# A change to a kernel

A Trainium2 kernel in raw Bass. Each change is traced through the code before it is run; then its result is given, and at the end why.

## The inputs

From the reference program:

~~~python
kernel_name = 'mk_prb_d4_jaxref_r8_2ae51d'
~~~

The reference program's inputs, by name, type and shape:

~~~text
L0_attn_x: float32 [16, 256, 128]
L0_attn_log_A: float32 [128, 64]
L0_attn_B_param: float32 [128, 64]
L0_attn_C_param: float32 [128, 64]
L0_attn_D_param: float32 [128]
L0_attn_log_dt: float32 [128]
L0_attn_ln_gamma: float32 [128]
L0_attn_ln_beta: float32 [128]
L0_attn_W_out: float32 [128, 128]
L0_attn_b_out: float32 [128]
L0_ffn_ln_scale: float32 [128]
L0_ffn_ln_bias: float32 [128]
L0_ffn_gate_w: float32 [8, 128]
L0_ffn_Wg: float32 [8, 128, 256]
L0_ffn_Wu: float32 [8, 128, 256]
L0_ffn_Wd: float32 [8, 256, 128]
L0_ffn_sWg: float32 [128, 256]
L0_ffn_sWu: float32 [128, 256]
L0_ffn_sWd: float32 [256, 128]
L1_attn_Wq: float32 [128, 128]
L1_attn_Wk: float32 [128, 128]
L1_attn_Wv: float32 [128, 128]
L1_attn_Wo: float32 [128, 128]
L1_attn_bo: float32 [128]
L1_ffn_w_gate: int32 [384, 128]
L1_ffn_w_up: int32 [384, 128]
L1_ffn_w_down: int32 [128, 384]
L2_attn_Wq: float32 [128, 128]
L2_attn_bq: float32 [128]
L2_attn_Wk: float32 [128, 128]
L2_attn_bk: float32 [128]
L2_attn_Wv: float32 [128, 128]
L2_attn_bv: float32 [128]
L2_attn_Wo: float32 [128, 128]
L2_attn_bo: float32 [128]
L2_ffn_w1_w: float32 [512, 128]
L2_ffn_w1_s: float32 [512]
L2_ffn_w2_w: float32 [512, 128]
L2_ffn_w2_s: float32 [512]
L2_ffn_h1_w: float32 [512, 512]
L2_ffn_h1_s: float32 [512]
L2_ffn_h2_w: float32 [512, 512]
L2_ffn_h2_s: float32 [512]
L2_ffn_w3_w: float32 [128, 512]
L2_ffn_w3_s: float32 [128]
L3_attn_Wq: float32 [128, 128]
L3_attn_Wk: float32 [128, 128]
L3_attn_Wv: float32 [128, 128]
L3_attn_Wo: float32 [128, 128]
L3_ffn_cn_w1: float32 [128, 128]
L3_ffn_cn_b1: float32 [128]
L3_ffn_cn_w2: float32 [128, 64]
L3_ffn_cn_b2: float32 [64]
L3_ffn_cn_w3: float32 [64, 32]
L3_ffn_cn_b3: float32 [32]
L3_ffn_cn_w4: float32 [32, 1]
L3_ffn_cn_b4: float32 [1]
L3_ffn_gc_w1: float32 [128, 64]
L3_ffn_gc_b1: float32 [64]
L3_ffn_gc_w2: float32 [64, 32]
L3_ffn_gc_b2: float32 [32]
L3_ffn_gc_w3: float32 [32, 1]
L3_ffn_gc_b3: float32 [1]
L3_ffn_adaptive_range: float32 [1]
~~~

## The kernel

This version passes the check below. Parts that the changes do not touch are left out, as marked.

~~~python
from contextlib import ExitStack
import concourse.bass as bass
from concourse import mybir
F32 = mybir.dt.float32
F16 = mybir.dt.float16
I32 = mybir.dt.int32
ALU = mybir.AluOpType
ACT = mybir.ActivationFunctionType
AX = mybir.AxisListType
P = 128
BATCH, SEQ, DM = 16, 256, 128
TILES = BATCH * SEQ // P
CHUNK = 512
NCH = BATCH * SEQ // CHUNK
TPC = CHUNK // P
NST = 64
NE = 8
INTER = 256
IT = INTER // P
# ... lines 20 to 25 stand in the diff
def spread(ap, dims):
    return bass.AP(tensor=ap.tensor, offset=ap.offset, ap=[list(ap.ap[0])] + dims)
class Program:
    def __init__(self, nc, ctx, dram, out):
        self.nc, self.ctx, self.dram, self.out = nc, ctx, dram, out
        self.stage_sems = ExitStack()
        self.used = []
    def sem(self, name):
        s = self.stage_sems.enter_context(self.nc.semaphore(name))
        self.used.append(s)
        return s
# ... lines 37 to 44 left out
        self.retired = []
    def sb(self, name, shape, dt=F32, ctx=None):
# ... lines 47 to 53 stand in the diff
    with nc.Block() as block:
        @block.gpsimd
        def _(pool):
            for count, name in enumerate(split):
                pool.tensor_copy(k.w_hi[name][:], k.w[name][:]).then_inc(hi_made, 1)
            for count, name in enumerate(split):
                pool.wait_ge(hi_made, count + 1)
                pool.tensor_tensor(k.w_lo[name][:], k.w[name][:], k.w_hi[name][:], ALU.subtract)
# ... lines 62 to 69 stand in the diff
            for t in range(TILES):
                if t >= 8:
                    dve.wait_ge(turned, t - 7)
                dve.tensor_scalar(z[:, t % 8, :], k.x[:, t, :], mv[:, t, 0:1], rstd[:, t:t + 1],
# ... lines 74 to 80 stand in the diff
                act.activation(k.xT[:, c * CHUNK:(c + 1) * CHUNK], k.ps[:, c % 2, :], ACT.Copy).then_inc(copied, 1)
        @block.tensor
        def _(pe):
            for t in range(TILES):
# ... lines 85 to 87 left out
                pe.transpose(k.ps[:, t // 4 % 2, t % 4 * P:t % 4 * P + P], z[:, t % 8, :], k.ident[:]).then_inc(turned, 1)
# ... lines 89 to 91 left out
QT = TILES // XQ
PAIRS, N_EX = (NE + 1) * IT, NE + 1
# ... lines 94 to 99 stand in the diff
    k.w_hi, k.w_lo = {}, {}
    k.late0 = [late for layer, late in k.late.items() if 0 < layer < UPTO]
    sb = lambda name, shape, dt=F32: k.sb(name, shape, dt, ctx=ctx)
    shared = sb("gate_up_then_toeplitz", [P, 2 * (NE + 1) * INTER])
    wg = {n: shared[:, m * (NE + 1) * INTER:(m + 1) * (NE + 1) * INTER].rearrange("p (e i) -> p e i", i=INTER)
          for m, n in enumerate("gu")}
    w_hi = {n: sb(f"w_hi_{n}", [P, NE + 1, INTER], F16) for n in "gu"}
    w_lo = {n: sb(f"w_lo_{n}", [P, NE + 1, INTER], F16) for n in "gu"}
    wd = sb("w_Wd", [P, NE + 1, IT, DM])
    w_out, gate = sb("w_W_out", [P, DM]), sb("w_gate", [P, NE])
    ffn_scale, ffn_bias, log_dt = (sb(f"w_{n}", [P, 1]) for n in ("ffn_scale", "ffn_bias", "log_dt"))
    gamma, beta, b_out = (sb(f"w_{n}", [P, DM]) for n in ("gamma", "beta", "b_out"))
    log_A, B, C = (sb(f"w_{n}", [P, NST]) for n in ("log_A", "B", "C"))
# ... lines 113 to 116 left out
    dt, ea, nr, cb = sb("ssm_dt", [P, 1]), sb("ssm_ea", [P, NST]), sb("ssm_nr", [P, NST]), sb("ssm_cb", [P, NST])
    rate_T = sb("ssm_rate_T", [P, 2, P // 2])
    powers = sb("ssm_powers", [P, 2, P // 2, KD])
    kn = sb("ssm_k", [P, 2, SEQ])
# ... lines 121 to 127 stand in the diff
    red, inv = sb("gate_red", [P, TILES]), sb("gate_inv", [P, TILES])
    weight = sb("gate_weight", [P, TILES, NE])
    toe = shared[:, 0:2 * CH * SEQ].rearrange("p (m c t) -> p m c t", m=2, c=CH)
    ysb = sb("conv_ysb", [P, 2, 2, SEQ])
    yc = sb("conv_chunk", [P, 2, CHUNK])
    sg, h = sb("ex_sg", [P, 2, CHUNK]), sb("ex_h_sb", [P, 3, IT, CHUNK])
# ... lines 134 to 140 stand in the diff
    v2_done, std2_done, s2_done = k.sem("second_v"), k.sem("second_s"), k.sem("second_r")
    ea_done, step = k.sem("ssm_pre"), k.sem("ssm_step")
    rate_mm, rate_copied, arg_ready, exp_done = k.sem("ssm_rate_mm"), k.sem("ssm_rate"), k.sem("ssm_arg"), k.sem("ssm_exp")
    factors_ready, k_mm, k_copied = k.sem("ssm_factors"), k.sem("ssm_mm"), k.sem("ssm_k_copied")
    k_stored, zero_set, rows_set = k.sem("ssm_stored"), k.sem("ssm_zeroed"), k.sem("stacked_rows_set")
    prepared, logits_done = k.sem("gate_prepared"), k.sem("gate_logits")
    chain, exped = k.sem("gate_chain"), k.sem("gate_exp")
    x_plus, w_hi_done, w_lo_done = k.sem("x_plus"), k.sem("w_hi"), k.sem("w_lo")
# ... lines 149 to 152 left out
    yc_in, o_mm, o_added = [k.sem(f"out_in{m}") for m in range(2)], k.sem("out_mm"), k.sem("out_added")
    gate_mm, up_mm, sg_ready, h_ready = k.sem("ex_gate"), k.sem("ex_up"), k.sem("ex_silu"), k.sem("ex_h")
# ... lines 155 to 160 stand in the diff
    KB = (KERNEL, LOGITS)
    rates = k.ps[:, KERNEL, SEQ:SEQ + P].rearrange("p (s c) -> p s c", s=2)
# ... lines 163 to 168 left out
    with nc.Block() as block:
        @block.sync
        def _(sp):
            xs = d["L0_attn_x"].rearrange("b (h p) d -> p (b h) d", p=P)
            def column(dst, src, sem):
                sp.dma_start(dst[:], src.rearrange("(p a) -> p a", a=1)).then_inc(sem, 16)
            def everywhere(dst, src, sem):
                sp.dma_start(dst[:], bass.AP(tensor=src.tensor, offset=src.offset, ap=[[0, P], [1, DM]])).then_inc(sem, 16)
# ... lines 177 to 196 stand in the diff
            for e in range(NE):
                sp.dma_start(wd[:, e], d["L0_ffn_Wd"][e].rearrange("(t p) d -> p t d", p=P)).then_inc(wd_in, 16)
            sp.dma_start(wd[:, NE], d["L0_ffn_sWd"].rearrange("(t p) d -> p t d", p=P)).then_inc(wd_in, 16)
            sp.dma_start(w_out[:], d["W_outT"]).then_inc(wout_in, 16)
            sp.wait_ge(zero_set, 1)
            sp.dma_start(k.kpad[:, SEQ:KPAD], zero[:]).then_inc(k_stored, 16)
            sp.wait_ge(k_copied, 2)
            for j in range(4):
                dst = bass.AP(tensor=k.kpad.tensor, offset=j * KPAD, ap=[[KD, KD], [4 * KPAD, 2 * KD], [1, KD]])
                sp.dma_start(dst, kn[32 * j:32 * j + KD].rearrange("p h (c b) -> p (h c) b", b=KD)).then_inc(k_stored, 16)
            sp.wait_ge(k_stored, 80)
            def toeplitz(s):
                if s >= 2:
                    sp.wait_ge(c_mm, s - 1)
                src = bass.AP(tensor=k.kpad.tensor, offset=s * CH * KPAD, ap=[[1, P], [KPAD, CH], [1, SEQ]])
                sp.dma_start(toe[:, s % 2], src).then_inc(t_in[s % 2], 16)
            def store_y(s):
                sp.wait_ge(y_copied, s + 1)
                for j in range(4):
                    sp.dma_start(yv[s, j], ysb[32 * j:32 * j + BATCH, s % 2]).then_inc(y_stored[s % 2], 16)
            toeplitz(0)
            toeplitz(1)
            for s in range(STEPS):
# ... lines 220 to 241 stand in the diff
            sp.wait_ge(rows_set, 96)
        @block.gpsimd
        def _(pool):
            pool.memset(k.ident[:], 0.0).then_inc(const, 1)
# ... lines 246 to 249 left out
            pool.iota(order_i[:], pattern=[[-1, NE]], base=NE, channel_multiplier=0).then_inc(const, 1)
            pool.wait_ge(const, 5)
            for m in (k.ident, k.ident16):
                pool.affine_select(out=m[:], in_=m[:], compare_op=ALU.not_equal, fill=1.0, base=0,
                                   pattern=[[-1, P]], channel_multiplier=1).then_inc(ident_made, 1)
# ... lines 255 to 262 stand in the diff
            pool.wait_ge(const, 8)
            pool.affine_select(out=k.mask_qk[:], in_=k.mask_qk[:], compare_op=ALU.is_ge, fill=MASKED,
                               base=0, pattern=[[0, 4], [-1, P]], channel_multiplier=1)
            def split_x(c):
                at = slice(c * CHUNK, (c + 1) * CHUNK)
                pool.wait_ge(xT_ready, c + 1)
# ... lines 269 to 288 left out
            for c in range(1, NCH):
                residual(c)
                if c + 1 < NCH:
                    split_x(c + 1)
        @block.scalar
        def _(act):
# ... lines 295 to 300 stand in the diff
                act.activation(std[:, q * QT:q * QT + QT], mv[:, q * QT:q * QT + QT, 1], ACT.Sqrt,
                               bias=k.eps[:, 0:1]).then_inc(std_done, 1)
# ... lines 303 to 318 stand in the diff
            act.activation(pr[:], pr[:], ACT.Exp).then_inc(exped, 1)
            act.wait_ge(arg_ready, 2)
            act.activation(powers[:], powers[:], ACT.Exp).then_inc(exp_done, 1)
            for n in range(NCH * PAIRS):
                act.wait_ge(gate_mm, n + 1)
# ... lines 324 to 353 stand in the diff
                for c in range(64):
                    j, c4 = c % 4, c // 4
                    for half in range(2):
                        at = slice(64 * half, 64 * half + 64)
# ... lines 358 to 363 stand in the diff
                        row = (half * 4 + j) * KD
                        ins = pe.matmul(o, at_zero[:], d_row[:, row:row + KD], start=False, stop=True,
                                        skip_group_check=True)
                ins.then_inc(k_mm, 1)
            def product(bank, n, e, it, c):
                at = slice(c * CHUNK, (c + 1) * CHUNK)
                hi, lo = (part[n][:, e, it * P:it * P + P] for part in (w_hi, w_lo))
# ... lines 371 to 408 left out
            def project_out(c):
# ... lines 410 to 414 left out
                for t in range(TPC):
                    ins = pe.matmul(k.ps[:, CB[c % 2], t * P:t * P + P], yc[:, c % 2, t * P:t * P + P], w_out[:],
                                    start=True, stop=True)
                ins.then_inc(o_mm, 1)
# ... lines 419 to 428 stand in the diff
                    convolve(conv_step(ge))
                if out_chunk(ge) is not None:
                    if out_chunk(ge) == 0:
                        pe.wait_ge(wout_in, 16)
# ... lines 433 to 435 left out
        def _(dve):
            dve.memset(k.ps[:], 0.0)
            def statistics(q):
# ... lines 439 to 442 left out
                for t in range(q * QT, q * QT + QT):
                    dve.bn_aggr(mv[:, t, :], st[:, t, :]).then_inc(aggr_done, 1)
            def normalize(q):
                dve.wait_ge(std_done, q + 1)
                dve.reciprocal(rstd[:, q * QT:q * QT + QT], std[:, q * QT:q * QT + QT]).then_inc(rstd_done, 1)
                dve.wait_ge(rstd_done, q + 1)
# ... lines 449 to 475 stand in the diff
                n_chain += 1
                ins.then_inc(chain, 1)
                dve.wait_ge(chain, n_chain)
            def rows(a):
                return a[:].unsqueeze(2).to_broadcast([P, TILES, NE])
# ... lines 481 to 564 left out
            stats_at = {max((c + 1) * N_EX + 2, WOUT_AT + 2 + c): c for c in range(NCH - 1)}
            def next_statistics(c):
# ... lines 567 to 573 stand in the diff
                if ge == 0:
                    kernel_factors()
# ... lines 576 to 581 stand in the diff
                    second_norm(ge - 2)
                if ge >= 2 and (ge - 2) % N_EX == 0:
                    dve.wait_ge(x_plus, 2 * ((ge - 2) // N_EX) + 2)
# ... lines 585 to 593 left out
            add(NCH * N_EX - 2, NCH * N_EX)
# ... lines 595 to 606 stand in the diff
        self.kbl = [k.sb(f"{tag}_kbl{m}", [P, NG, 4, SEQ], F16, ctx=ctx) for m in range(2)]
        self.va = [k.sb(f"{tag}_va{m}", [P, 2, HEADS, 32], ctx=ctx) for m in range(2)]
    def load_scores(self, sp, b, m):
        src = self.qs[sl(b, 1)].rearrange("b (g c) r t -> (b c r) g t", g=NG)
        k_src = self.ks[sl(b, 1)].rearrange("b (g c) r t -> (b c r) g t", g=NG)
        sp.dma_start(self.qst[m][:], src).then_inc(self.s_in[m], 16)
        for q in range(4):
# ... lines 614 to 642 stand in the diff
            def project(c):
                xc = k.xT[:, c * CHUNK:(c + 1) * CHUNK]
                pe.wait_ge(xT_ready, c + 1)
                for n, (bank, w) in enumerate(((Q_B[c % 2], wq), (K_B[c % 2], wk))):
# ... lines 647 to 655 left out
            for c in range(NCH):
                if c >= 2:
                    pe.wait_ge(xT_ready, c - 1)
                for t in range(c * TPC, c * TPC + TPC):
                    pe.wait_ge(z_ready, t + 1)
                    pe.transpose(k.ps[:, T_B[c % 2], t % TPC * P:t % TPC * P + P], z_of(t), k.ident[:]).then_inc(turned, 1)
                if c:
                    project(c - 1)
# ... lines 664 to 670 stand in the diff
                    act.wait_ge(qk_mm, c * 2 + n + 1)
                    if c >= HB:
                        act.wait_ge(stored[c % HB], c // HB * 96)
                    act.activation(hi[:, c % HB, n, :], k.ps[:, bank, :], ACT.Copy).then_inc(hi_done, 1)
                act.wait_ge(v_mm, c + 1)
                act.activation(k.v[:, c * TPC:c * TPC + TPC, :], k.ps[:, V_B[c % 2], :].rearrange("p (t c) -> p t c", c=P),
                               ACT.Copy).then_inc(v_done, 1)
            for c in range(NCH):
                act.wait_ge(turned, c * TPC + TPC)
                act.activation(k.xT[:, c * CHUNK:(c + 1) * CHUNK], k.ps[:, T_B[c % 2], :], ACT.Copy).then_inc(xT_ready, 1)
                if c:
                    evacuate(c - 1)
# ... lines 683 to 690 stand in the diff
            def normalize(c):
                for t in range(c * TPC, c * TPC + TPC):
                    if z_out is None and t >= 8:
                        dve.wait_ge(turned, t - 7)
                    dve.tensor_scalar(z_of(t), k.x[:, t, :], mv[:, t, 0:1], rstd[:, t:t + 1],
                                      ALU.subtract, ALU.mult).then_inc(z_ready, 1)
            def low_parts(c):
                for n, bank in enumerate((Q_B[c % 2], K_B[c % 2])):
                    dve.wait_ge(hi_done, c * 2 + n + 1)
                    if c >= HB:
                        dve.wait_ge(stored[c % HB], c // HB * 96)
                    dve.tensor_tensor(lo[:, c % HB, n, :], k.ps[:, bank, :], hi[:, c % HB, n, :],
                                      ALU.subtract).then_inc(lo_done, 1)
            for c in range(NCH):
# ... lines 705 to 729 stand in the diff
    scale = 1.0 / float(HD) ** 0.5
    BLK = [(0, 0), (1, 0), (1, 1)]
    s_in, v_set, blk_set = at.s_in, at.v_set, at.blk_set
    qst, kst, qbl, kbl, va = at.qst, at.kst, at.qbl, at.kbl, at.va
# ... lines 734 to 741 left out
    back_copied, o_mm, x_added = k.sem(f"{tag}_bc"), k.sem(f"{tag}_o"), k.sem(f"{tag}_xa")
    S_B, T_B, PV_B, CT_B, MISC_B = (0, 1), (2, 3), (4, 5), 6, 7
    with ExitStack() as st, nc.Block() as block:
# ... lines 745 to 755 left out
        def steps(engine, step):
# ... lines 757 to 760 left out
            with engine.Fori(0, BATCH // 2 - 2) as j:
                step((j + 2, 0), (j + 1, 1), (j + 1, 0), (j, 1))
                step((j + 2, 1), (j + 2, 0), (j + 1, 1), (j + 1, 0))
            for s in range(BATCH, BATCH + 3):
# ... lines 765 to 770 stand in the diff
                at.load_scores(sp, b, m)
# ... lines 772 to 782 left out
            def step(new, mid, old, done):
# ... lines 784 to 794 left out
        def _(pool):
# ... lines 796 to 811 left out
            def step(new, mid, old, done):
# ... lines 813 to 847 left out
            def values(batch, g):
                h, m = batch
                pe.wait_ge(p_ready, 2 + b_of(batch) * 12 + g * 3 + 3)
                pe.wait_ge(p_masked, b_of(batch) * 8 + g * 2 + 2)
                pe.wait_ge(cx_ready, b_of(batch) * NG + g + 1)
                for j in range(4):
                    o = k.ps[32 * j:32 * j + 32, PV_B[g % 2], 0:SEQ]
                    pe.matmul(o, va[m][:, 0, 4 * g + j, :], p0[:, g, j, :], start=True, stop=False)
                    ins = pe.matmul(o[:, P:SEQ], va[m][:, 1, 4 * g + j, :], p1[:, g, j, :], start=False, stop=True)
                ins.then_inc(pv_mm, 1)
# ... lines 858 to 921 left out
        def _(act):
            act.sem_inc(p_ready, 2)
            act.sem_inc(back_copied, 1)
            def step(new, mid, old, done):
# ... lines 926 to 931 left out
                for g in range(NG):
# ... lines 933 to 937 left out
                    if old is not None:
                        b = b_of(old)
                        for n, (qt, kt) in enumerate(BLK):
# ... lines 941 to 943 left out
                            dst = p0[:, g, :, qt * P:qt * P + P] if kt == 0 else p1[:, g, :, :]
# ... lines 945 to 948 left out
        def _(dve):
# ... lines 950 to 978 left out
            def step(new, mid, old, done):
# ... lines 980 to 995 left out
                if done is not None:
# ... lines 997 to 1001 left out
                    dve.tensor_tensor(xs, xs, k.ps[:, CT_B, 0:SEQ].rearrange("p (t c) -> p t c", c=P),
                                      ALU.add).then_inc(x_added, 1)
# ... lines 1004 to 1006 left out
def ffn1(k):
# ... lines 1008 to 1014 stand in the diff
        wg, wu = k.sb("f1_wg", [P, HID1], ctx=st), k.sb("f1_wu", [P, HID1], ctx=st)
# ... lines 1016 to 1061 left out
        def _(dve):
# ... lines 1063 to 1071 left out
            def down(c):
                i = c[0] * 2 + c[1]
                dve.wait_ge(down_mm, i + 1)
                xs = k.x[:, sl(i * TPC, TPC), :]
                dve.tensor_tensor(xs, xs, k.ps[:, 6 + c[1], :].rearrange("p (t c) -> p t c", c=P),
# ... lines 1077 to 1083 stand in the diff
WIN = 3
def layer2_body(k):
    nc, w = k.nc, k.w
    prep = k.sem("l2_prep")
    q_mm, copied, pj_ready, s_mm = k.sem("w_qkv"), k.sem("w_copied"), k.sem("w_pj"), k.sem("w_s")
    m_cp, mx_step, d_ready, e_ready = k.sem("w_m"), k.sem("w_mx"), k.sem("w_d"), k.sem("w_e")
# ... lines 1090 to 1096 stand in the diff
    with ExitStack() as st, nc.Block() as block:
        h1 = k.sb("f2_h1", [P, KT2, CHUNK], ctx=st)
        h2 = k.sb("f2_h2", [P, KT2, CHUNK], ctx=st)
# ... lines 1100 to 1130 left out
        def _(pe):
# ... lines 1132 to 1136 left out
            with pe.Fori(0, NCH // 2) as pair:
                for i in (pair * 2, pair * 2 + 1):
                    at = sl(i * CHUNK, CHUNK)
                    def product(bank, name, t):
                        hi, lo = (part[name][:, t * P:t * P + P] for part in (k.w_hi, k.w_lo))
# ... lines 1142 to 1218 left out
        def _(dve):
# ... lines 1220 to 1225 left out
            with dve.Fori(0, NCH // 2) as pair:
                for i in (pair * 2, pair * 2 + 1):
# ... lines 1228 to 1265 left out
                    dve.wait_ge(d_mm, 1 + i + 1)
                    xs = k.x[:, sl(i * TPC, TPC), :]
                    dve.tensor_tensor(xs, xs, k.ps[:, OUT_B, :].rearrange("p (t c) -> p t c", c=P),
# ... lines 1269 to 1275 stand in the diff
        weight(c, "a2" + n, [P, DM], d[f"a2{n}T"])
    for n in "qkv":
        column(c, "a2b" + n, d["L2_attn_b" + n])
# ... lines 1279 to 1292 left out
        for part, name in ((k.w_hi, "hi"), (k.w_lo, "lo")):
# ... lines 1294 to 1340 left out
def coupling(k, beta, z):
    nc, w = k.nc, k.w
    G = range(GROUPS)
# ... lines 1344 to 1347 left out
    factor, turned = [k.sem(f"c_factor{g}") for g in G], [k.sem(f"c_twisted{g}") for g in G]
    out_ready, x_plus = [k.sem(f"c_out{g}") for g in G], [k.sem(f"c_xplus{g}") for g in G]
    x_final, stored = k.sem("c_x_final"), k.sem("out_stored")
    HT = GT // 2
    LAST = CYCLES - 1
    with ExitStack() as st, nc.Block() as block:
# ... lines 1354 to 1478 left out
        def _(sp):
            dst = k.out.rearrange("b (h p) d -> p (b h) d", p=P)
# ... lines 1481 to 1497 left out
def layer3(k):
    w, beta = k.w, k.beta
    loads_arrived(k, 3)
    with ExitStack() as c:
        z = k.sb("xn_tok3", [P, TILES, DM], ctx=c)
        with ExitStack() as a:
            k.v = k.sb("v_all3", [P, TILES, DM], ctx=a)
            at = Heads(k, "at3", a)
            front(k, at, z, w["a3q"], w["a3k"], w["a3v"])
            attend(k, at, w["a3o"], None)
        global_net(k, beta)
        coupling(k, beta, z)
UPTO = 99
def loads_arrived(k, layer):
    arrived, loads = k.late[layer]
# ... lines 1513 to 1524 left out
def layer1(k):
    loads_arrived(k, 1)
    w = k.w
    with ExitStack() as a:
        k.v = k.sb("v_all1", [P, TILES, DM], ctx=a)
        at = Heads(k, "at1", a)
        front(k, at, None, w["a1q"], w["a1k"], w["a1v"])
        attend(k, at, w["a1o"], w["a1bo"])
    ffn1(k)
def build(nc, dram, out):
    with ExitStack() as ctx:
        k = Program(nc, ctx, dram, out)
        k.ps = ctx.enter_context(nc.psum_tensor("banks", [P, 8, 512], F32))
        k.x = k.sb("x_res", [P, TILES, DM])
        k.xT = k.sb("xnT", [P, BATCH * SEQ])
# ... lines 1540 to 1545 stand in the diff
        k.yT = nc.dram_tensor("conv_out", (DM, BATCH, SEQ), F32).ap()
        k.stacked = {tag: tuple(nc.dram_tensor(f"{tag}_{n}_stacked", (BATCH, P, ROWS, SEQ), F16).ap() for n in "qk")
# ... lines 1548 to 1552 left out
        def column(c, name, src):
            weight(c, name, [P, 1], src.rearrange("(p a) -> p a", a=1))
# ... lines 1555 to 1557 left out
        for layer, declare in ((1, lambda: layer1_weights(k, ctx, weight, everywhere)),
# ... lines 1559 to 1561 left out
            k.late[layer] = (ctx.enter_context(nc.semaphore(f"weights{layer}_arrived")), k.loads)
# ... lines 1563 to 1617 left out
~~~

## The check

Each version is built for the chip and then run in the instruction-level simulator with its race detector on. The run must end, and the outputs must be finite and agree with the reference within bounds. A version can fail by a data race, a semaphore race, a deadlock, NaN or inf, wrong values, a read of memory that it has not written, or a refusal by the build. The simulator fills memory that was never written with NaN and refuses most reads of bytes that still belong to an earlier tile.

## Change 1, to the kernel above

~~~diff
--- before.py
+++ after.py
@@ -20,6 +20,7 @@
 HEADS, HD = 16, 8
 NG = 4
 EPS = 1e-5
+ZEROS = 1024
 MASKED = -60000.0
 def sl(i, n):
     return bass.ds(i, n)
@@ -47,7 +48,7 @@
         return (ctx or self.ctx).enter_context(self.nc.sbuf_tensor(name, shape, dt))
 def norm(k, tag, split):
     nc = k.nc
-    aggr_done, std_done = k.sem(f"{tag}_aggr"), k.sem(f"{tag}_std")
+    std_done = k.sem(f"{tag}_std")
     rstd_done, z_ready, turned = k.sem(f"{tag}_rstd"), k.sem(f"{tag}_z"), k.sem(f"{tag}_turned")
     copied, hi_made = k.sem(f"{tag}_copied"), k.sem(f"{tag}_weights_hi")
     mv, std, rstd, z = k.mv, k.std, k.rstd, k.z8
@@ -62,8 +63,6 @@
             k.clear_retired(pool)
         @block.vector
         def _(dve):
-            for t in range(TILES):
-                dve.bn_aggr(mv[:, t, :], k.st[:, t, :]).then_inc(aggr_done, 1)
             dve.wait_ge(std_done, 1)
             dve.reciprocal(rstd[:], std[:]).then_inc(rstd_done, 1)
             dve.wait_ge(rstd_done, 1)
@@ -74,7 +73,6 @@
                                   ALU.subtract, ALU.mult).then_inc(z_ready, 1)
         @block.scalar
         def _(act):
-            act.wait_ge(aggr_done, TILES)
             act.activation(std[:], mv[:, :, 1], ACT.Sqrt, bias=k.eps[:, 0:1]).then_inc(std_done, 1)
             for c in range(NCH):
                 act.wait_ge(turned, 4 * c + 4)
@@ -94,6 +92,7 @@
 CH = 8
 STEPS = DM // CH
 CONV_AT, WOUT_AT = 8, 30
+E_FIRST = 3
 KD = 16
 def layer0(k, ctx):
     nc, d = k.nc, k.dram
@@ -121,7 +120,7 @@
     d_row, at_zero = sb("ssm_d_row", [1, P]), sb("ssm_at_zero", [1, KD])
     u = [k.w[n][:].rearrange("p k o -> p (k o)").rearrange("p (b d) -> p b d", d=DM) for n in ("h1", "h2")]
     zero = sb("ssm_zero", [P, P])
-    row_const = sb("stacked_rows", [P, 2, SEQ], F16)
+    ones16 = sb("ones16", [HEADS, SEQ], F16)
     v2, std2, s2 = sb("second_var", [P, TILES]), sb("second_std", [P, TILES]), sb("second_rstd", [P, TILES])
     gs, bias = sb("gate_scaled", [P, NE]), sb("gate_bias", [P, P])
     pr, first, second, tmp = (sb(f"gate_{n}", [P, TILES, NE]) for n in ("p", "first", "second", "tmp"))
@@ -134,7 +133,8 @@
     st, mv, std, rstd = k.st, k.mv, k.std, k.rstd
     x_in = [k.sem(f"x_arrived{q}") for q in range(XQ)]
     ssm_in, gate_in, ln_in = k.sem("ssm_weights_in"), k.sem("gate_weights_in"), k.sem("ln_weights_in")
-    gu_in, wd_in, wout_in = k.sem("gate_up_in"), k.sem("down_in"), k.sem("w_out_in")
+    gu_in = [k.sem(f"gate_up_in{m}") for m in range(2)]
+    wd_in, wout_in, rate_in, row_in = k.sem("down_in"), k.sem("w_out_in"), k.sem("ssm_rate_in"), k.sem("ssm_row_in")
     const, ident_made = k.sem("constants"), k.sem("ident_made")
     stats_done, aggr_done, std_done = k.sem("n0_stats"), k.sem("n0_aggr"), k.sem("n0_std")
     rstd_done, z_ready, turned, xT_ready = k.sem("n0_rstd"), k.sem("n0_z"), k.sem("n0_turned"), k.sem("n0_xT")
@@ -155,6 +155,7 @@
     down_mm, acc_done = k.sem("ex_down"), k.sem("ex_acc")
     GB, UB, OB, CB = (0, 1), (2, 3), (4, 5), (6, 7)
     LOGITS, KERNEL = 6, 7
+    PARTS = (slice(0, E_FIRST), slice(E_FIRST, N_EX))
     lg = k.ps[:, LOGITS, 0:TILES * NE].rearrange("p (t e) -> p t e", e=NE)
     lb = k.ps[:, LOGITS, TILES * NE:TILES * NE + NE]
     yv = k.yT.rearrange("(s g j) b t -> s j b g t", g=2, j=4)
@@ -177,20 +178,24 @@
             def load_x(q):
                 sp.dma_start(k.x[:, q * QT:q * QT + QT, :], xs[:, q * QT:q * QT + QT, :]).then_inc(x_in[q], 16)
             load_x(0)
+            column(log_dt, d["L0_attn_log_dt"], rate_in)
+            sp.dma_start(log_A[:], d["L0_attn_log_A"]).then_inc(rate_in, 16)
             load_x(1)
-            column(log_dt, d["L0_attn_log_dt"], ssm_in)
-            sp.dma_start(log_A[:], d["L0_attn_log_A"]).then_inc(ssm_in, 16)
+            sp.dma_start(gate[:], d["gate_wT"]).then_inc(gate_in, 16)
+            column(ffn_scale, d["L0_ffn_ln_scale"], gate_in)
+            column(ffn_bias, d["L0_ffn_ln_bias"], gate_in)
             load_x(2)
             sp.dma_start(B[:], d["L0_attn_B_param"]).then_inc(ssm_in, 16)
             sp.dma_start(C[:], d["L0_attn_C_param"]).then_inc(ssm_in, 16)
             load_x(3)
-            sp.dma_start(d_row[:], d["D_row"].rearrange("(a p) -> a p", a=1)).then_inc(ssm_in, 16)
-            sp.dma_start(gate[:], d["gate_wT"]).then_inc(gate_in, 16)
-            column(ffn_scale, d["L0_ffn_ln_scale"], gate_in)
-            column(ffn_bias, d["L0_ffn_ln_bias"], gate_in)
             for n in "gu":
-                sp.dma_start(wg[n][:, 0:NE, :], d["L0_ffn_W" + n].rearrange("e p i -> p e i")).then_inc(gu_in, 16)
-                sp.dma_start(wg[n][:, NE, :], d["L0_ffn_sW" + n]).then_inc(gu_in, 16)
+                sp.dma_start(wg[n][:, 0:E_FIRST, :],
+                             d["L0_ffn_W" + n][0:E_FIRST].rearrange("e p i -> p e i")).then_inc(gu_in[0], 16)
+            for n in "gu":
+                sp.dma_start(wg[n][:, E_FIRST:NE, :],
+                             d["L0_ffn_W" + n][E_FIRST:NE].rearrange("e p i -> p e i")).then_inc(gu_in[1], 16)
+                sp.dma_start(wg[n][:, NE, :], d["L0_ffn_sW" + n]).then_inc(gu_in[1], 16)
+            sp.dma_start(d_row[:], d["D_row"].rearrange("(a p) -> a p", a=1)).then_inc(row_in, 16)
             everywhere(gamma, d["L0_attn_ln_gamma"], ln_in)
             everywhere(beta, d["L0_attn_ln_beta"], ln_in)
             everywhere(b_out, d["L0_attn_b_out"], ln_in)
@@ -220,22 +225,22 @@
                 if s + 2 < STEPS:
                     toeplitz(s + 2)
                 store_y(s)
-            for arrived, weights in k.late0:
-                for dst, from_dram in weights:
-                    sp.dma_start(dst, from_dram).then_inc(arrived, 16)
             for m in range(2):
                 sp.wait_ge(y_stored[m], STEPS // 2 * 64)
-            sp.wait_ge(zero_set, 2)
-            zeros = row_const[:, 0, :].unsqueeze(1).to_broadcast([P, BATCH, SEQ])
-            ones = row_const[0:HEADS, 1, :].unsqueeze(1).to_broadcast([HEADS, BATCH, SEQ])
-            for stacks in k.stacked.values():
-                for dst in stacks:
-                    sp.dma_start(dst[:, :, 3, :].rearrange("b c t -> c b t"), zeros).then_inc(rows_set, 16)
             for c in range(NCH):
                 if c >= 2:
                     sp.wait_ge(o_mm, c - 1)
                 sp.dma_start(yc[:, c % 2].rearrange("d (b t) -> d b t", b=2),
                              k.yT[:, 2 * c:2 * c + 2, :]).then_inc(yc_in[c % 2], 16)
+            for arrived, weights in k.late0:
+                for dst, from_dram in weights:
+                    sp.dma_start(dst, from_dram).then_inc(arrived, 16)
+            sp.wait_ge(zero_set, 2)
+            zeros = k.zero16[:, 0:SEQ].unsqueeze(1).to_broadcast([P, BATCH, SEQ])
+            ones = ones16[:].unsqueeze(1).to_broadcast([HEADS, BATCH, SEQ])
+            for stacks in k.stacked.values():
+                for dst in stacks:
+                    sp.dma_start(dst[:, :, 3, :].rearrange("b c t -> c b t"), zeros).then_inc(rows_set, 16)
             sp.wait_ge(rows_set, 64)
             for _, ks in k.stacked.values():
                 sp.dma_start(ks[:, 0:P:HD, 3, :].rearrange("b c t -> c b t"), ones).then_inc(rows_set, 16)
@@ -255,8 +260,8 @@
             pool.tensor_copy(lags[:], lags_i[:]).then_inc(const, 1)
             pool.tensor_copy(order[:], order_i[:]).then_inc(const, 1)
             pool.memset(zero[:], 0.0).then_inc(zero_set, 1)
-            pool.memset(row_const[:, 0, :], 0.0)
-            pool.memset(row_const[:, 1, :], 1.0)
+            pool.memset(k.zero16[:], 0.0)
+            pool.memset(ones16[:], 1.0)
             pool.memset(at_zero[:, 0:KD - 1], 0.0)
             pool.memset(at_zero[:, KD - 1:KD], 1.0).then_inc(zero_set, 1)
             pool.memset(k.mask_qk[:], 0.0).then_inc(const, 1)
@@ -295,6 +300,13 @@
             def copy_turned(c):
                 act.wait_ge(turned, 4 * c + 4)
                 act.activation(k.xT[:, c * CHUNK:(c + 1) * CHUNK], k.ps[:, OB[c % 2], :], ACT.Copy).then_inc(xT_ready, 1)
+            def high_parts(m):
+                act.wait_ge(gu_in[m], 32 + 32 * m)
+                for n in "gu":
+                    act.activation(w_hi[n][:, PARTS[m]], wg[n][:, PARTS[m]], ACT.Copy).then_inc(w_hi_done, 1)
+            act.wait_ge(rate_in, 32)
+            act.activation(dt[:], log_dt[:], ACT.Exp).then_inc(ea_done, 1)
+            act.activation(ea[:], log_A[:], ACT.Exp).then_inc(ea_done, 1)
             act.wait_ge(const, 5)
             for q in range(XQ):
                 act.wait_ge(aggr_done, q * QT + QT)
@@ -303,16 +315,11 @@
                 if q >= 1:
                     copy_turned(2 * q - 2)
                     copy_turned(2 * q - 1)
+            high_parts(0)
             act.wait_ge(v2_done, 2)
             act.activation(std2[:], v2[:], ACT.Sqrt, bias=k.eps[:, 0:1]).then_inc(std2_done, 1)
             copy_turned(6)
             copy_turned(7)
-            act.wait_ge(gu_in, 64)
-            for n in "gu":
-                act.activation(w_hi[n][:], wg[n], ACT.Copy).then_inc(w_hi_done, 1)
-            act.wait_ge(ssm_in, 80)
-            act.activation(dt[:], log_dt[:], ACT.Exp).then_inc(ea_done, 1)
-            act.activation(ea[:], log_A[:], ACT.Exp).then_inc(ea_done, 1)
             act.wait_ge(rate_mm, 1)
             act.activation(rate_T[:], rates, ACT.Copy).then_inc(rate_copied, 1)
             act.wait_ge(chain, 4)
@@ -324,30 +331,43 @@
                 if n >= 2:
                     act.wait_ge(h_ready, n - 1)
                 act.activation(sg[:, n % 2, :], k.ps[:, GB[n % 2], :], ACT.Silu).then_inc(sg_ready, 1)
-                if n == 3:
+                if n == 0:
+                    high_parts(1)
+                if n == 5:
                     act.wait_ge(k_mm, 1)
                     for half in range(2):
                         act.activation(kn[:, half, :], k.ps[:, KB[half], 0:SEQ], ACT.Copy).then_inc(k_copied, 1)
         @block.tensor
         def _(pe):
+            def rate_turns():
+                pe.wait_ge(step, 2)
+                for half in range(2):
+                    at = slice(64 * half, 64 * half + 64)
+                    for n, a in enumerate((nr, cb)):
+                        ins = pe.matmul(rates[at, n, :], a[at, :], k.ident[at, at], start=True, stop=True)
+                ins.then_inc(rate_mm, 1)
+            def logits(c):
+                pe.wait_ge(xT_ready, c + 1)
+                for t in range(c * TPC, c * TPC + TPC):
+                    pe.matmul(lg[:, t, :], k.xT[:, t * P:t * P + P], gs[:], start=True, stop=True)
             pe.wait_ge(ident_made, 2)
-            for t in range(TILES):
-                if t % 4 == 0 and t >= 8:
-                    pe.wait_ge(xT_ready, t // 4 - 1)
-                pe.wait_ge(z_ready, t + 1)
-                pe.transpose(k.ps[:, OB[t // 4 % 2], t % 4 * P:t % 4 * P + P], z[:, t, :], k.ident[:]).then_inc(turned, 1)
-            pe.wait_ge(step, 2)
-            for half in range(2):
-                at = slice(64 * half, 64 * half + 64)
-                for n, a in enumerate((nr, cb)):
-                    ins = pe.matmul(rates[at, n, :], a[at, :], k.ident[at, at], start=True, stop=True)
-            ins.then_inc(rate_mm, 1)
-            pe.wait_ge(prepared, 2)
-            for t in range(TILES):
-                if t % 4 == 0:
-                    pe.wait_ge(xT_ready, t // 4 + 1)
-                pe.matmul(lg[:, t, :], k.xT[:, t * P:t * P + P], gs[:], start=True, stop=True)
-            pe.matmul(lb, bias[:], gate[:], start=True, stop=True).then_inc(logits_done, 1)
+            for c in range(NCH):
+                if c >= 2:
+                    pe.wait_ge(xT_ready, c - 1)
+                for t in range(c * TPC, c * TPC + TPC):
+                    pe.wait_ge(z_ready, t + 1)
+                    pe.transpose(k.ps[:, OB[c % 2], t % 4 * P:t % 4 * P + P], z[:, t, :], k.ident[:]).then_inc(turned, 1)
+                if c == 2:
+                    rate_turns()
+                    pe.wait_ge(prepared, 2)
+                    pe.matmul(lb, bias[:], gate[:], start=True, stop=True)
+                if c >= 2:
+                    logits(c - 2)
+            logits(NCH - 2)
+            pe.wait_ge(xT_ready, NCH)
+            for t in range(TILES - TPC, TILES):
+                ins = pe.matmul(lg[:, t, :], k.xT[:, t * P:t * P + P], gs[:], start=True, stop=True)
+            ins.then_inc(logits_done, 1)
             def kernel_sums():
                 pe.wait_ge(factors_ready, 1)
                 pe.wait_ge(chain, 2)
@@ -358,6 +378,7 @@
                         pe.matmul(k.ps[32 * j:32 * j + KD, KB[half], c4 * KD:c4 * KD + KD], powers[at, 0, c, :],
                                   powers[at, 1, c, :], start=(c4 == 0), stop=False, skip_group_check=True)
                 pe.wait_ge(zero_set, 2)
+                pe.wait_ge(row_in, 16)
                 for half in range(2):
                     for j in range(4):
                         o = k.ps[32 * j:32 * j + KD, KB[half], 0:SEQ].rearrange("p (c b) -> p c b", b=KD)[:, :, KD - 1]
@@ -419,10 +440,13 @@
             pe.wait_ge(w_lo_done, 2)
             for ge in range(NCH * N_EX):
                 c, e = ge // N_EX, ge % N_EX
+                if ge == E_FIRST:
+                    pe.wait_ge(w_lo_done, 4)
                 gate_up(c, e)
                 if ge == 1:
+                    pe.wait_ge(wd_in, 16 * N_EX)
+                if ge == 2:
                     kernel_sums()
-                    pe.wait_ge(wd_in, 16 * N_EX)
                 if ge:
                     down((ge - 1) // N_EX, (ge - 1) % N_EX)
                 if conv_step(ge) is not None:
@@ -449,27 +473,31 @@
                 for t in range(q * QT, q * QT + QT):
                     dve.tensor_scalar(z[:, t, :], k.x[:, t, :], mv[:, t, 0:1], rstd[:, t:t + 1],
                                       ALU.subtract, ALU.mult).then_inc(z_ready, 1)
+            def low_parts(m):
+                for i, n in enumerate("gu"):
+                    dve.wait_ge(w_hi_done, 2 * m + i + 1)
+                    dve.tensor_tensor(w_lo[n][:, PARTS[m]], wg[n][:, PARTS[m]], w_hi[n][:, PARTS[m]],
+                                      ALU.subtract).then_inc(w_lo_done, 1)
             statistics(0)
             for q in range(XQ):
                 if q + 1 < XQ:
                     statistics(q + 1)
+                if q == 1:
+                    dve.wait_ge(ea_done, 2)
+                    dve.tensor_scalar(nr[:], ea[:], dt[:, 0:1], -1.0, ALU.mult, ALU.mult).then_inc(step, 1)
+                    dve.wait_ge(ssm_in, 32)
+                    dve.scalar_tensor_tensor(out=cb[:], in0=B[:], scalar=dt[:, 0:1], in1=C[:],
+                                             op0=ALU.mult, op1=ALU.mult).then_inc(step, 1)
+                    dve.wait_ge(gate_in, 48)
+                    dve.tensor_scalar(gs[:], gate[:], ffn_scale[:, 0:1], None, ALU.mult).then_inc(prepared, 1)
+                    dve.tensor_copy(bias[:], ffn_bias[:].to_broadcast([P, P])).then_inc(prepared, 1)
                 normalize(q)
             dve.tensor_tensor(v2[:], rstd[:], rstd[:], ALU.mult).then_inc(v2_done, 1)
-            dve.wait_ge(gate_in, 48)
-            dve.tensor_scalar(gs[:], gate[:], ffn_scale[:, 0:1], None, ALU.mult).then_inc(prepared, 1)
-            dve.tensor_copy(bias[:], ffn_bias[:].to_broadcast([P, P])).then_inc(prepared, 1)
             dve.wait_ge(v2_done, 1)
             dve.tensor_tensor(v2[:], v2[:], mv[:, :, 1], ALU.mult).then_inc(v2_done, 1)
+            low_parts(0)
             dve.wait_ge(std2_done, 1)
             dve.reciprocal(s2[:], std2[:]).then_inc(s2_done, 1)
-            for m, n in enumerate("gu"):
-                dve.wait_ge(w_hi_done, m + 1)
-                dve.tensor_tensor(w_lo[n][:], wg[n], w_hi[n][:], ALU.subtract).then_inc(w_lo_done, 1)
-            dve.wait_ge(ea_done, 2)
-            dve.tensor_scalar(nr[:], ea[:], dt[:, 0:1], -1.0, ALU.mult, ALU.mult).then_inc(step, 1)
-            dve.wait_ge(ssm_in, 80)
-            dve.scalar_tensor_tensor(out=cb[:], in0=B[:], scalar=dt[:, 0:1], in1=C[:],
-                                     op0=ALU.mult, op1=ALU.mult).then_inc(step, 1)
             n_chain = 0
             def link(ins):
                 nonlocal n_chain
@@ -567,7 +595,10 @@
                 dve.wait_ge(acc_done, (c + 1) * N_EX)
                 dve.wait_ge(o_added, c + 1)
                 for t in range(c * TPC, c * TPC + TPC):
-                    dve.bn_stats(st[:, t, :], k.x[:, t, :])
+                    dve.bn_stats(st[:, t, :], k.x[:, t, :]).then_inc(stats_done, 1)
+                dve.wait_ge(stats_done, TILES + c * TPC + TPC)
+                for t in range(c * TPC, c * TPC + TPC):
+                    dve.bn_aggr(mv[:, t, :], st[:, t, :])
             dve.wait_ge(ln_in, 48)
             for ge in range(NCH * N_EX):
                 gated(ge)
@@ -576,6 +607,7 @@
                     gate_probabilities()
                     pick(first, pr)
                 if ge == 1:
+                    low_parts(1)
                     gate_second()
                     gate_weights()
                 if 1 < ge <= XQ + 1:
@@ -595,12 +627,16 @@
             add(NCH * N_EX - 1, NCH * N_EX)
             next_statistics(NCH - 1)
 ROWS = 4
+HB = 3
 class Heads:
     def __init__(self, k, tag, ctx):
         self.tag = tag
         self.qs, self.ks = k.stacked[tag]
         self.s_in = [k.sem(f"{tag}_sin{m}") for m in range(2)]
         self.v_set, self.blk_set = k.sem(f"{tag}_vs"), k.sem(f"{tag}_bs")
+        self.stored = [k.sem(f"{tag}_st{m}") for m in range(HB)]
+        self.hi = k.sb(f"{tag}_hi_sb", [P, HB, 2, CHUNK], F16, ctx=ctx)
+        self.lo = k.sb(f"{tag}_lo_sb", [P, HB, 2, CHUNK], F16, ctx=ctx)
         self.qst = [k.sb(f"{tag}_qst{m}", [P, NG, SEQ], F16, ctx=ctx) for m in range(2)]
         self.kst = [k.sb(f"{tag}_kst{m}", [P, NG, SEQ], F16, ctx=ctx) for m in range(2)]
         self.qbl = [k.sb(f"{tag}_qbl{m}", [P, NG, 4, SEQ], F16, ctx=ctx) for m in range(2)]
@@ -614,29 +650,18 @@
             sp.dma_start(self.kbl[m][32 * q:32 * q + 32, :, q, :], k_src[32 * q:32 * q + 32]).then_inc(self.s_in[m], 16)
 def front(k, at, z_out, wq, wk, wv):
     nc, tag = k.nc, at.tag
-    aggr_done, std_done, rstd_done = k.sem(f"{tag}_aggr"), k.sem(f"{tag}_std"), k.sem(f"{tag}_rstd")
+    std_done, rstd_done = k.sem(f"{tag}_std"), k.sem(f"{tag}_rstd")
     z_ready, turned, xT_ready = k.sem(f"{tag}_z"), k.sem(f"{tag}_turned"), k.sem(f"{tag}_xT")
     qk_mm, v_mm = k.sem(f"{tag}_qk"), k.sem(f"{tag}_v")
     hi_done, lo_done, v_done = k.sem(f"{tag}_hi"), k.sem(f"{tag}_lo"), k.sem(f"{tag}_vd")
-    HB = 3
-    stored = [k.sem(f"{tag}_st{m}") for m in range(HB)]
     T_B, Q_B, K_B, V_B = (0, 1), (2, 3), (4, 5), (6, 7)
-    st, mv, std, rstd = k.st, k.mv, k.std, k.rstd
-    with ExitStack() as ctx, nc.Block() as block:
-        hi = k.sb(f"{tag}_hi_sb", [P, HB, 2, CHUNK], F16, ctx=ctx)
-        lo = k.sb(f"{tag}_lo_sb", [P, HB, 2, CHUNK], F16, ctx=ctx)
+    mv, std, rstd = k.mv, k.std, k.rstd
+    hi, lo, stored = at.hi, at.lo, at.stored
+    with nc.Block() as block:
         def z_of(t):
             return k.z8[:, t % 8, :] if z_out is None else z_out[:, t, :]
         @block.gpsimd
         def _(pool):
-            for m in range(2):
-                pool.memset(at.kbl[m][:], 0.0).then_inc(at.blk_set, 1)
-            for m in range(2):
-                pool.memset(at.qbl[m][:], 0.0).then_inc(at.blk_set, 1)
-                pool.memset(at.va[m][:], 0.0).then_inc(at.v_set, 1)
-            pool.wait_ge(at.v_set, 2)
-            for m in range(2):
-                pool.memset(at.va[m][:, :, :, HD:HD + 1], 1.0).then_inc(at.v_set, 1)
             k.clear_retired(pool)
         @block.tensor
         def _(pe):
@@ -664,7 +689,6 @@
             project(NCH - 1)
         @block.scalar
         def _(act):
-            act.wait_ge(aggr_done, TILES)
             act.activation(std[:], mv[:, :, 1], ACT.Sqrt, bias=k.eps[:, 0:1]).then_inc(std_done, 1)
             def evacuate(c):
                 for n, bank in enumerate((Q_B[c % 2], K_B[c % 2])):
@@ -683,8 +707,6 @@
             evacuate(NCH - 1)
         @block.vector
         def _(dve):
-            for t in range(TILES):
-                dve.bn_aggr(mv[:, t, :], st[:, t, :]).then_inc(aggr_done, 1)
             dve.wait_ge(std_done, 1)
             dve.reciprocal(rstd[:], std[:]).then_inc(rstd_done, 1)
             dve.wait_ge(rstd_done, 1)
@@ -705,25 +727,43 @@
                 normalize(c)
                 if c >= 2:
                     low_parts(c - 2)
+                if c == 4:
+                    for m in range(2):
+                        dve.memset(at.va[m][:], 0.0).then_inc(at.v_set, 1)
+                if c == 6:
+                    dve.wait_ge(at.v_set, 2)
+                    for m in range(2):
+                        dve.memset(at.va[m][:, :, :, HD:HD + 1], 1.0).then_inc(at.v_set, 1)
             low_parts(NCH - 2)
             low_parts(NCH - 1)
         @block.sync
         def _(sp):
+            for block_tiles in (at.kbl, at.qbl):
+                for tile in block_tiles:
+                    flat = tile[:].rearrange("p g j t -> p (g j t)").rearrange("p (n z) -> p n z", z=ZEROS)
+                    sp.dma_start(flat, k.zero16[:].unsqueeze(1).to_broadcast([P, NG * 4 * SEQ // ZEROS, ZEROS])
+                                 ).then_inc(at.blk_set, 16)
+            def rows(dst, c, first, step, n):
+                return dst[2 * c:2 * c + 2, :, first:first + step * (n - 1) + 1:step, :].rearrange("b c r t -> c b r t")
+            def twice(part, c, n):
+                return part[:, c % HB, n, :].rearrange("p (b t) -> p b t", b=2).unsqueeze(2).to_broadcast([P, 2, 2, SEQ])
+            def once(part, c, n):
+                return part[:, c % HB, n, :].rearrange("p (b t) -> p b t", b=2)
             def store(c):
                 sp.wait_ge(lo_done, c * 2 + 2)
-                for dst, n, parts in ((at.qs, 0, (hi, hi, lo)), (at.ks, 1, (hi, lo, hi))):
-                    for r, part in enumerate(parts):
-                        sp.dma_start(dst[2 * c:2 * c + 2, :, r, :].rearrange("b c t -> c b t"),
-                                     part[:, c % HB, n, :].rearrange("p (b t) -> p b t", b=2)).then_inc(stored[c % HB], 16)
+                for b in range(2):
+                    sp.dma_start(rows(at.qs, c, 0, 1, 2)[:, b], twice(hi, c, 0)[:, b]).then_inc(stored[c % HB], 16)
+                    sp.dma_start(rows(at.ks, c, 0, 2, 2)[:, b], twice(hi, c, 1)[:, b]).then_inc(stored[c % HB], 16)
+                for dst, n, r in ((at.qs, 0, 2), (at.ks, 1, 1)):
+                    sp.dma_start(dst[2 * c:2 * c + 2, :, r, :].rearrange("b c t -> c b t"),
+                                 once(lo, c, n)).then_inc(stored[c % HB], 16)
             for c in range(NCH):
                 store(c)
                 if c == 2:
                     sp.wait_ge(stored[0], 96)
+                    sp.wait_ge(at.blk_set, 64)
                     for m in range(2):
-                        sp.wait_ge(at.blk_set, m + 1)
                         at.load_scores(sp, m, m)
-            for m in range(HB):
-                sp.wait_ge(stored[m], (NCH - m + HB - 1) // HB * 96)
     k.free_retired()
 def attend(k, at, wo, bo):
     nc, tag = k.nc, at.tag
@@ -765,6 +805,8 @@
                 step(None, of(s - 1), of(s - 2), of(s - 3))
         @block.sync
         def _(sp):
+            for m in range(HB):
+                sp.wait_ge(at.stored[m], (NCH - m + HB - 1) // HB * 96)
             def load_scores(batch):
                 b, m = b_of(batch), batch[1]
                 sp.wait_ge(s_mm, b * 12 + 1)
@@ -1008,7 +1050,7 @@
     nc, w = k.nc, k.w
     dequant = k.sem("f1_dequant")
     gate_mm, up_mm, sg_ready, h_ready = k.sem("f1_gate"), k.sem("f1_up"), k.sem("f1_silu"), k.sem("f1_h")
-    down_mm, added = k.sem("f1_down"), k.sem("f1_add")
+    down_mm, added, stats_done = k.sem("f1_down"), k.sem("f1_add"), k.sem("f1_stats")
     with ExitStack() as st, nc.Block() as block:
         sg = k.sb("f1_sg", [P, KT1, CHUNK], ctx=st)
         h = k.sb("f1_h_sb", [P, 2, KT1, CHUNK], ctx=st)
@@ -1077,7 +1119,10 @@
                                   ALU.add).then_inc(added, 1)
                 dve.wait_ge(added, i + 3)
                 for t in range(TPC):
-                    dve.bn_stats(k.st[:, sl(i * TPC + t, 1), :], k.x[:, sl(i * TPC + t, 1), :])
+                    dve.bn_stats(k.st[:, sl(i * TPC + t, 1), :], k.x[:, sl(i * TPC + t, 1), :]).then_inc(stats_done, 1)
+                dve.wait_ge(stats_done, i * TPC + TPC)
+                for t in range(TPC):
+                    dve.bn_aggr(k.mv[:, sl(i * TPC + t, 1), :], k.st[:, sl(i * TPC + t, 1), :])
             passes(dve, gated, down)
 HID2 = 512
 KT2 = HID2 // P
@@ -1090,7 +1135,7 @@
     tail_step, y_ready = k.sem("w_tail"), k.sem("w_y")
     a_mm, sg_ready, h_ready = k.sem("f2_a"), k.sem("f2_sg"), k.sem("f2_h")
     b_mm, g1_done, c_mm, g2_done = k.sem("f2_b"), k.sem("f2_g1"), k.sem("f2_c"), k.sem("f2_g2")
-    d_mm, x_added = k.sem("f2_d"), k.sem("f2_x")
+    d_mm, x_added, stats_done = k.sem("f2_d"), k.sem("f2_x"), k.sem("f2_stats")
     OUT_B, W_B = 4, (5, 6, 7)
     scale = 1.0 / float(HD) ** 0.5
     MXS, TLS = 2, 10
@@ -1269,7 +1314,10 @@
                                       ALU.add).then_inc(x_added, 1)
                     dve.wait_ge(x_added, 1 + i + 1)
                     for t in range(TPC):
-                        dve.bn_stats(k.st[:, sl(i * TPC + t, 1), :], k.x[:, sl(i * TPC + t, 1), :])
+                        dve.bn_stats(k.st[:, sl(i * TPC + t, 1), :], k.x[:, sl(i * TPC + t, 1), :]).then_inc(stats_done, 1)
+                    dve.wait_ge(stats_done, i * TPC + TPC)
+                    for t in range(TPC):
+                        dve.bn_aggr(k.mv[:, sl(i * TPC + t, 1), :], k.st[:, sl(i * TPC + t, 1), :])
 def layer2_weights(k, c, weight, everywhere, column):
     d = k.dram
     for n in "qkvo":
@@ -1540,6 +1588,7 @@
         k.ident, k.ident16 = k.sb("ident", [P, P]), k.sb("ident16", [P, P], F16)
         k.mask_qk = k.sb("mask_qk", [P, 4, P], F16)
         k.eps = k.sb("eps", [P, 1])
+        k.zero16 = k.sb("zero16", [P, ZEROS], F16)
         k.st, k.mv = k.sb("ln_stats", [P, TILES, 6]), k.sb("ln_mv", [P, TILES, 2])
         k.std, k.rstd, k.z8 = k.sb("ln_std", [P, TILES]), k.sb("ln_rstd", [P, TILES]), k.sb("ln_z", [P, 8, DM])
         k.kpad = nc.dram_tensor("kernel_padded", (DM, KPAD), F32).ap()
~~~

### Trace

1. The diff in order:
 - ZEROS = 1024 is added.
 - `norm`: `bn_aggr` and `aggr_done` are dropped.
 - layer0 tiles: `E_FIRST = 3`; `row_const` becomes `ones16` [16,256].
 - layer0 semaphores: `gu_in` becomes two, and `rate_in`, `row_in` and `PARTS` are new.
 - layer0 SP: loads are reordered, gate/up is loaded in two parts, late weights and stacked rows move after `yc`.
 - Pool: memsets of `zero16` and `ones16`.
 - ACT: `high_parts(m)`, early Exp, `kn` copy at n == 5 instead of 3.
 - PE: transposes, rate turns and logits interleave; `kernel_sums` goes from ge 1 to ge 2; a wait on `w_lo_done` 4 comes at ge 3.
 - DVE: `low_parts(0)` before the loop, `low_parts(1)` at ge 1; the rate factors at q == 1; `bn_aggr` in `next_statistics`.
 - Heads/front/attend: `hi`, `lo`, `stored` move to Heads, `kbl`/`qbl` are zeroed by DMA, `va` by DVE, four of the six stores are reshaped, and the final waits move to attend.
 - ffn1 and layer2_body: `bn_aggr` joins the loop. build: `zero16`.

2. Early Exp. ACT waits `rate_in` 32; two DMAs give 32. `ea_done` reaches 2. DVE at q = 1 waits 2, then `ssm_in` 32 (B and C) and `gate_in` 48 (three DMAs). `d_row` gets `row_in` 16, waited by PE before use. All operands are written first.

3. Can the PE interleave deadlock? QT = 8. PE at c = 2 needs z 8..11, from `normalize(1)`, which follows `step` 2 and `prepared` 2 on DVE. ACT at q = 1 copies chunks 0 and 1, needing only `normalize(0)`. c = 3 needs `xT_ready` 2, c = 4 needs 3 (ACT q = 2), c = 7 needs 6 (q = 3). `high_parts(0)` waits only for loads. DVE reaches `v2_done` 2 after `normalize(3)`, and ACT then copies chunks 6 and 7. No cycle.

4. PSUM: transposes use banks 4 and 5, logits bank 6, rates bank 7. ACT reads bank 7 after `rate_mm`; the logits written meanwhile are in bank 6. `logits_done` sits on the last matmul, and the Trainium skill's TensorE page says matmuls complete in program order, so `lb` is covered too.

5. Split counts. `high_parts(0)` waits `gu_in[0]` 32 (two DMAs); `high_parts(1)` waits 32+32 = 64 (four DMAs). `w_hi_done` goes 2, then 4; `low_parts(m)` waits 1, 2, then 3, 4. PE waits `w_lo_done` 2 before the loop and 4 at ge = 3, before the first expert of the second part. Operand counts agree.

6. Who else writes the bytes that the later `low_parts(1)` reads? `toe = shared[:, 0:2 * CH * SEQ]` is columns 0..4095 of `shared`. `wg["g"]` is columns 0..2303 and `wg["u"]` is 2304..4607. Experts 3..8 of "g" are 768..2303, and of "u" 3072..4607. `toeplitz(0)` writes 0..2047, `toeplitz(1)` 2048..4095. Both overlap what `low_parts(1)` reads. Before the change every subtraction preceded the DVE loop, hence `factors_ready`.

7. What must precede `toeplitz(0)` now? SP waits `k_copied` 2, then `k_stored` 80. `k_copied` comes from ACT at n == 5, after `k_mm` 1, from `kernel_sums` on PE at ge == 2. `kernel_sums` waits `factors_ready` 1, `chain` 2, `zero_set` 2, `row_in` 16. `factors_ready` belongs to `kernel_factors()` at DVE ge == 0, and `chain` 2 is below the 4 that ACT needs before its loop. None is later than `low_parts(1)` at DVE ge == 1.

8. Does the shift to n == 5 close it? ACT at n = 5 runs `act.wait_ge(h_ready, n - 1)`, i.e. 4. IT = 2, so n = 0..3 are ge 0 and 1; `h_ready` 4 comes from `gated(1)`. On DVE at ge = 1 the order is `gated(1)`, then `low_parts(1)`. The first increment that follows `low_parts(1)` on that semaphore is the fifth, in `gated(2)`, and n = 5 does not ask for it.

9. Does PE supply the edge? The wait on `w_lo_done` 4 is at ge == 3, after `kernel_sums` at ge == 2. `gate_up` for ge = 2 fills pairs 4 and 5; its lines are left out, but reuse of the two-deep banks needs only pairs 2 and 3, `h_ready` 4 at most. A demand for 5 at pair 5 would be more than the banks need. `down(1)` follows `kernel_sums`. At ge == 1 the `wd_in` wait and `down(0)` need only loads and `gated(0)`.

10. Does SP have another wait? Between `wout_in` and `toeplitz(0)` it has `zero_set` 1, `k_copied` 2, `k_stored` 80; `toeplitz` waits `c_mm` only for s >= 2. ACT's own read of `wg` in `high_parts(1)` (n == 0) precedes its n == 5 copies, so `w_hi` is ordered. The DVE read for `w_lo` is not: nothing printed puts it before the DMA writes of `toe[:, 0]` and `toe[:, 1]`. This is a write-after-read race.

11. Remaining places. Stacked rows: four DMAs give 64, two more 96. Late weights now issue later than before, still after all convolution steps. `next_statistics` waits 32 + 4c + 4, given one increment per tile in the unprinted `statistics`.

12. Front. Zeroing: 4·4·256/1024 = 4 repeats, four DMAs give `blk_set` 64, waited before `load_scores`. Any unprinted attend waits on `blk_set` cannot be checked, though smaller thresholds would be met. Stores: 4 + 2 DMAs = 96 per chunk; Q rows are hi, hi, lo and K rows hi, lo, hi, as before. Attend's waits are 288, 288, 192 for 3, 3, 2 chunks. `va`: `v_set` 2 is waited before the ones.

13. ffn1 and layer2_body: four increments per i, wait 4i + 4, which matches. `mv` then feeds one consumer per producer: front 1, norm, front 3. Layer 0 grows by 2048 + 512 − 1024 bytes; the total cannot be formed.

14. Weighing. The deadlock, count and shape questions close. The missing edge between `low_parts(1)` and the toeplitz loads is structural, although in time the DMA may well come later. The forecast is a data race on `shared`, detected in layer 0. The residual doubt is an unseen wait in `gate_up`.

Verdict before the run: it fails with a data race (chance of passing: 17 in 100).

### Result

The version failed with a data race.

~~~text
RaceCondition: Single-core race (core 0)
WRITE(gate_up_then_toeplitz) without proper synchronization with prior op READ(gate_up_then_toeplitz) which is DVE instruction #130, but this WRITE is only synchronized with DVE instructions through #129. The current op is SDMA packets on HWDGE queue of SP (qSPDynamicHW) engines 0,1,2,3,4,5,6,7,8,9,10,11,12,13,14,15 (#36 on engine 0).
Prior Instruction I-3501 : DVE TensorTensor wait:S[w_hi]>=3 out=[dt.float16@w_lo_g_set+768:[[2304, 128], [1, 1536]]] in=[dt.float32@gate_up_then_toeplitz_set+768:[[4608, 128], [1, 1536]], dt.float16@w_hi_g_set+768:[[2304, 128], [1, 1536]]] op=AluOpType.subtract  update:S[w_lo]++1
Current Instruction I-91 :  SP DMACopy wait:S[ssm_stored]>=80 out=[dt.float32@gate_up_then_toeplitz_set:[[4608, 128], [256, 8], [1, 256]]] in=[dt.float32@kernel_padded_set:[[1, 128], [384, 8], [1, 256]]] queue=qSPDynamicHW mode=Copy oob_is_err=True cce_op=AluOpType.bypass single_packet=False ant_dge_precooked=True  update:S[conv_toeplitz0]+=16
~~~

## Trying a fix

Steps 6 to 10 found this fault. DVE #130, I-3501, is the "g" subtraction of `low_parts(1)`; the SP write I-91 is `toeplitz(0)`, ordered only through #129. `sp.wait_ge(w_lo_done, 4)` before both toeplitz loads covers the "g" and "u" reads.

~~~diff
--- before.py
+++ after.py
@@ -211,4 +211,5 @@
                 sp.dma_start(dst, kn[32 * j:32 * j + KD].rearrange("p h (c b) -> p (h c) b", b=KD)).then_inc(k_stored, 16)
             sp.wait_ge(k_stored, 80)
+            sp.wait_ge(w_lo_done, 4)
             def toeplitz(s):
                 if s >= 2:
~~~

The fourth `w_lo_done` increment completes the last DVE read of `shared`, and its `w_hi_done` waits order the ACT reads. `low_parts(1)` needs no toeplitz data, so no cycle appears, and no tile or count changes. The residual risk is a fault the first one hid in later layers, chiefly in any left-out waits of attend on `blk_set`, whose increments are now 16 each. That risk is moderate. Chance of passing: 77 in 100.

The patched version passed the check.

The pass confirms the missing edge: SP now waits for all four subtractions. It cures the fault; the patched version was not run on a chip. `toeplitz(0)` writes only columns 0..2047 and needs count 3, so the one wait is a count stricter than that load needs; `toeplitz(1)` also overwrites "u" columns and needs count 4. The forecast's worry over possible waits of attend on `blk_set` was a guess at left-out lines; the run reported nothing there.

## Why change 1 failed

In the passing kernel PE's `pe.wait_ge(w_lo_done, 2)` stood before the loop and so before `kernel_sums()`, and it covered both whole-tensor subtractions. SP inherited that order through `k_copied`.

The rule comes from the Trainium skill's architecture overview: engines run independently and only semaphores order them. On a chip the DMA may overwrite weights before DVE reads them, giving wrong `w_lo`. Nothing in the program rules that out (not run).

The trace in hindsight. The forecast before the run was right, and by the true cause. Steps 6 to 10 decided it, and they hold.

Steps 7 to 9 rested in part on the unprinted `kernel_factors`, `gated` and `gate_up`. The failing run settled that doubt for the reported pair. The trace named no second fault, and the patched version passed the whole check, so none of the later closures, for `front`, ffn1 and layer2_body, hid a fault that the check finds.

To carry over. When a read of a buffer that is reused under another name is moved later, in whole or in part, follow the overwriting DMA's waits back and check that they include the last reader's completion, not merely an instruction issued just before it.
